# A change to a kernel

A Trainium2 kernel in raw Bass. Each change is traced through the code before it is run; then its result is given, and at the end why.

## The inputs

From the reference program:

~~~python
kernel_name = 'mk_decoder_preln_d1_seqx_r8_259a26'
~~~

The reference program's inputs, by name, type and shape:

~~~text
x: float32 [32, 64, 256]
ctx_2048: float32 [32, 64, 256]
L0_attn_Wq: float32 [256, 256]
L0_attn_Wk: float32 [256, 256]
L0_attn_Wv: float32 [256, 256]
L0_attn_Wo: float32 [256, 256]
L0_xattn_Wq: float32 [256, 256]
L0_xattn_bq: float32 [256]
L0_xattn_Wkv: float32 [256, 512]
L0_xattn_bkv: float32 [512]
L0_xattn_Wp: float32 [256, 256]
L0_xattn_bp: float32 [256]
L0_ffn_gate: float32 [8, 256]
L0_ffn_expert_bias: float32 [8]
L0_ffn_w1: float32 [8, 128, 256]
L0_ffn_w2: float32 [8, 256, 128]
L0_ffn_w3: float32 [8, 128, 256]
L0_ffn_shared_w1: float32 [128, 256]
L0_ffn_shared_w2: float32 [256, 128]
L0_ffn_shared_w3: float32 [128, 256]
~~~

## The kernel

This version passes the check below. Parts that the changes do not touch are left out, as marked.

~~~python
from contextlib import ExitStack
import numpy as np
import concourse.bass as bass
from concourse import mybir
F32 = mybir.dt.float32
BF16 = mybir.dt.bfloat16
F16 = mybir.dt.float16
U8 = mybir.dt.uint8
U16 = mybir.dt.uint16
ALU = mybir.AluOpType
ACT = mybir.ActivationFunctionType
AX = mybir.AxisListType
P = 128
D = 256
C = D // P
H = 16
HD = D // H
G = 4
E = 8
EG = 4
F = 128
NTOK = 32 * 64
T = NTOK // P
SEQ = 64
KEYS = 512
HALF = NTOK // 2
RING = 4
LAG = 4
EPS = 1e-5
LN255 = float(np.log(255.0))
MAGIC = 1.5 * 2.0 ** 23
FLOOR = 1e-8
BIG = 1e30
class Tile:
    def __init__(self, idx, least, par):
        self.idx, self.least, self.par = idx, least, par
    def __add__(self, n):
        return Tile(self.idx + n, self.least + n, (self.par + n) % 2)
    def starts(self):
        return isinstance(self.idx, int) and self.idx == 0
    def exists(self):
        return not isinstance(self.idx, int) or 0 <= self.idx < T
    def starts(self):
        return isinstance(self.idx, int) and self.idx == 0
    def exists(self):
        return not isinstance(self.idx, int) or 0 <= self.idx < T
    def count(self, n, extra=0):
        return self.idx * n + extra
    def due(self, n, extra=0):
        if isinstance(self.idx, int):
            return self.idx * n + extra if self.idx * n + extra > 0 else None
        assert self.least * n + extra > 0
        return self.idx * n + extra
    def pairs(self, n, extra=0):
        return (self.idx - self.par) * (n // 2) + extra
def over_tiles(eng, body, end=T - 2):
    for t in (0, 1):
        body(Tile(t, t, t % 2))
    with eng.Fori(2, end - 1, 2) as t:
        body(Tile(t, 2, 0))
        body(Tile(t + 1, 3, 1))
    for t in range(end, T + 1):
        body(Tile(t, t, t % 2))
def layer_kernel(nc, a):
    with ExitStack() as ctx:
        def sb(name, shape, dt=F32):
            return ctx.enter_context(nc.sbuf_tensor(name, shape, dt))
        def sem(name):
            return ctx.enter_context(nc.semaphore(name))
# ... lines 70 to 74 left out
        ones_row = sb("ones_row", [1, P])
# ... lines 76 to 83 left out
        b_k = sb("b_k", [1, D])
        b_v = sb("b_v", [P, C])
        w_p = sb("w_p", [P, C, D])
        b_p = sb("b_p", [1, D])
        w_gate = sb("w_gate", [P, C, E])
        b_expert = sb("b_expert", [P, E])
        w_s1 = sb("w_s1", [P, C, F])
# ... lines 91 to 111 left out
        cond_t = score[:, 0:2, :]
# ... lines 113 to 120 left out
        x_in = sb("x_in", [P, 2, D])
        x_one = sb("x_one", [P, 2, D])
        x_two = sb("x_two", [P, D])
# ... lines 124 to 152 left out
        xo_t = sb("xo_t", [P, C, P])
# ... lines 154 to 165 left out
        ps_score = ctx.enter_context(nc.psum_tensor("ps_score", [P, 2, 2, KEYS], F32))
        ps_pv = ctx.enter_context(nc.psum_tensor("ps_pv", [P, 512], F32))
        bank = {n: ctx.enter_context(nc.psum_tensor(f"ps_{n}", [P, 512], F32)) for n in (5, 6, 7)}
        bank_bf = {n: bank[n][:, :].bitcast(BF16) for n in bank}
        qkv_loaded = sem("qkv_loaded")
        kv_loaded = sem("kv_loaded")
        w_loaded = sem("w_loaded")
        stage_loaded = sem("stage_loaded")
        stage_cast = sem("stage_cast")
        const_made = sem("const_made")
# ... lines 176 to 200 left out
        ln_done = [sem(f"ln_done{i}") for i in range(3)]
# ... lines 202 to 204 left out
        qkv_kept = sem("qkv_kept")
# ... lines 206 to 214 left out
        ho_kept = sem("ho_kept")
        ho_projected = sem("ho_projected")
        one_done = sem("one_done")
        xq_made = sem("xq_made")
        q_chain = sem("q_chain")
        q_turned = sem("q_turned")
        q_kept = sem("q_kept")
# ... lines 222 to 224 left out
        xo_projected = sem("xo_projected")
        two_done = sem("two_done")
# ... lines 227 to 240 left out
        settled = sem("settled")
# ... lines 242 to 247 left out
        def _(sp):
            def load_x(t):
                if (due := (t + -1).due(1)) is not None:
                    sp.wait_ge(one_done, due)
                    sp.sem_inc(settled, 1)
                sp.dma_start(x_in[:, t.par, :], a["x"][bass.ds(t.idx, 1)].rearrange("o p d -> (o p) d")
                             ).then_inc(x_loaded[t.par], 16)
            load_x(Tile(0, 0, 0))
            for buf, name in ((ident, "ident"), (w_qkv, "w_qkv"), (rope_cos, "rope_cos"), (rope_sin, "rope_sin")):
                sp.dma_start(buf[:], a[name]).then_inc(qkv_loaded, 16)
            for c in range(C):
                sp.dma_start(cond_t[:, c, :], a["cond_t"][c]).then_inc(kv_loaded, 16)
            for buf, name in ((w_kv, "w_kv"), (b_k, "b_k"), (b_v, "b_v")):
                sp.dma_start(buf[:], a[name]).then_inc(kv_loaded, 16)
            for buf, name in ((w_o, "w_o"), (w_xq, "w_xq"), (b_xq, "b_xq"), (w_p, "w_p"),
                              (b_p, "b_p"), (w_gate, "w_gate"), (b_expert, "b_expert"),
                              (descending, "descending"), (w_s1, "w_s1"), (w_s3, "w_s3"),
                              (w_s2, "w_s2")):
                sp.dma_start(buf[:], a[name]).then_inc(w_loaded, 16)
            load_x(Tile(1, 1, 1))
            for n, name in enumerate(("w_1", "w_3", "w_2")):
# ... lines 269 to 271 left out
            def store(t):
                sp.wait_ge(out_done, t.count(1, 1))
                sp.sem_inc(settled, 1)
                sp.dma_start(a["out"][bass.ds(t.idx, 1)].rearrange("o p d -> (o p) d"), x_out[:]
                             ).then_inc(stored, 16)
            def body(t):
                for h in range(H):
                    if h == 9 and (t + 3).exists():
                        load_x(t + 3)
                    if t.exists():
                        sp.wait_ge(prob_ready, t.count(H, h + 1))
                        sp.sem_inc(settled, 1)
                        if (due := t.due(H, h - RING + 1)) is not None:
                            sp.wait_ge(pv_done, due)
                            sp.sem_inc(settled, 1)
                        sp.dma_start_transpose(prob_t[:, h % RING], prob[:, h % RING, :]
                                               ).then_inc(prob_turned[h % RING], 16)
                    if h == 1 and (t + -2).exists():
                        store(t + -2)
            load_x(Tile(2, 2, 0))
            sp.wait_ge(v_turned, T // 4)
            sp.wait_ge(stage_cast, 3)
            over_tiles(sp, body, end=T - 4)
            store(Tile(T - 1, T - 1, (T - 1) % 2))
            sp.wait_ge(stored, 16 * T)
        @block.gpsimd
        def _(pool):
# ... lines 299 to 320 left out
                pool.tensor_scalar(shift[:, kind:kind + 1], mean_var[:, kind, 0:1],
                                   rstd[:, kind:kind + 1], -1.0, ALU.mult, ALU.mult
                    ).then_inc(ln_scaled[kind], 1)
            def rope(t):
                pool.wait_ge(qkv_kept, t.count(2, 2))
                pool.sem_inc(settled, 1)
                if (due := t.due(8)) is not None:
# ... lines 328 to 352 left out
            def score_products(j, t):
                if j == 0:
                    pool.wait_ge(rope_done, t.count(4, 4))
                    pool.sem_inc(settled, 1)
                q = qk_rot[:, 0:H, :].rearrange("p (g j) d -> p g j d", g=G)[:, :, j, :]
                k = qk_rot[:, H:2 * H, :]
                fold(j, t, q.unsqueeze(2).to_broadcast([P, G, H, HD]),
                     k.unsqueeze(1).to_broadcast([P, G, H, HD]))
            def value_products(j, t):
                if j == 0:
                    pool.wait_ge(hs_exped, t.count(1, 1))
                    pool.sem_inc(settled, 1)
                pr = hs_exp[:, G * j:G * j + G, :]
                v = v_tok[:].rearrange("p t d -> p d t")
                fold(G + j, t, pr.unsqueeze(2).to_broadcast([P, G, HD, H]),
                     v.unsqueeze(1).to_broadcast([P, G, HD, H]))
            def body(t):
                a, n, m = t + 2, t + 1, t + -1
                for h in range(H):
                    if a.exists() and h == 0:
                        ln_scale(0, a)
                    if n.exists() and h == 0:
                        value_products(3, n)
                    if a.exists():
                        if h == 3:
                            rope(a)
                        if 5 <= h < 9:
                            score_products(h - 5, a)
                        if h >= 13:
                            value_products(h - 13, a)
                    if m.exists() and h == 6:
                        ln_scale(2, m)
                    if n.exists() and h == 7:
                        ln_scale(1, n)
            first, second = Tile(0, 0, 0), Tile(1, 1, 1)
            ln_scale(0, first)
            rope(first)
            for j in range(G):
                score_products(j, first)
            for j in range(G):
                value_products(j, first)
                if j == 2:
                    ln_scale(0, second)
            pool.wait_ge(k_split, T // 2)
            pool.memset(prob[:, 2:4], 1024.0).then_inc(prob_set, 1)
            rope(second)
            ln_scale(1, first)
            for j in range(G):
                score_products(j, second)
            for j in range(G - 1):
                value_products(j, second)
            over_tiles(pool, body)
        @block.scalar
        def _(act):
# ... lines 407 to 447 left out
            def ln_apply(kind, x, t):
                act.wait_ge(ln_scaled[kind], t.count(3, 3))
                if (due := t.due(1)) is not None:
                    act.wait_ge(ln_turned[kind], due)
                act.activation(normed[:, kind, :], x, ACT.Identity, bias=shift[:, kind:kind + 1],
                               scale=rstd[:, kind:kind + 1]).then_inc(ln_done[kind], 1)
            def ln_keep(kind, t):
                act.wait_ge(ln_turned[kind], t.count(1, 1))
                if (due := t.due((2, 1, 1)[kind])) is not None:
                    act.wait_ge((qkv_made, xq_made, gate_made)[kind], due)
                act.copy(normed_t[:, kind].rearrange("p c q -> p (c q)"), bank[5][:, 0:D]).then_inc(ln_kept[kind], 1)
# ... lines 459 to 468 left out
            def head_exp(t):
                act.wait_ge(hs_shift, t.count(2, 2))
                if (due := t.due(2)) is not None:
                    act.wait_ge(hs_summed, due)
                if (due := t.due(8)) is not None:
                    act.wait_ge(multiplied, due)
                act.activation(hs_exp[:], hs[:], ACT.Exp, scale=HD ** -0.5).then_inc(hs_exped, 1)
            def keep_ho(t):
                act.wait_ge(ho_turned, t.count(1, 1))
                if (due := t.due(1)) is not None:
                    act.wait_ge(ho_projected, due)
                act.copy(ho_t[:].rearrange("p c q -> p (c q)"), bank[5][:, 0:D]).then_inc(ho_kept, 1)
            def keep_queries(t):
                act.wait_ge(q_turned, t.count(1, 1))
                if (due := (t + -1).due(2 * H)) is not None:
                    act.wait_ge(score_made, due)
                act.copy(queries[:, t.par].rearrange("p a q -> p (a q)"), bank_bf[5]).then_inc(q_kept, 1)
# ... lines 486 to 503 left out
            def gate_and_shared(t):
                act.wait_ge(gate_made, t.count(1, 1))
                if (due := t.due(13)) is not None:
                    act.wait_ge(gate_chain, due)
                act.activation(gate_exp[:], bank[7][:, 0:E], ACT.Exp, scale=-1.0).then_inc(gate_exped, 1)
                if (due := t.due(2)) is not None:
                    act.wait_ge(shared_chain, due)
                act.activation(shared_tanh[:], bank[7][:, P:2 * P], ACT.Tanh, scale=0.5).then_inc(shared_tanhed, 1)
            def route(i, t):
                act.wait_ge(gate_chain, t.count(13, 13))
                act.wait_ge(ln_done[2], t.count(1, 1))
                if (due := t.due(2)) is not None:
                    act.wait_ge(routed_turned, due)
                for e in range(EG * i, EG * i + EG):
                    act.activation(routed[:, e, :], normed[:, 2, :], ACT.Copy, scale=routed_gate[:, e:e + 1]
                                   ).then_inc(routed_done, 1)
            def keep_routed(i, t):
                act.wait_ge(routed_turned, t.count(2, i + 1))
                if (due := t.due(2)) is not None:
                    act.wait_ge(hidden_made, due)
                act.copy(routed_t[:, EG * i:EG * i + EG].rearrange("p e c q -> p (e c q)"), bank_bf[6 + i]
                         ).then_inc(routed_kept, 1)
            def hidden_tanh(i, t):
                act.wait_ge(hidden_made, t.count(2, i + 1))
                if (due := t.due(4, 2 * i)) is not None:
                    act.wait_ge(hidden_chain, due)
                act.activation(tanh[:].rearrange("p e q -> p (e q)"), bank[(5, 7)[i]][:, :], ACT.Tanh, scale=0.5
                               ).then_inc(hidden_tanhed, 1)
            def body(t):
                a, n, m = t + 2, t + 1, t + -1
                for h in range(H):
                    if a.exists():
                        if h == 1:
                            ln_apply(0, x_in[:, a.par, :], a)
                        if h == 2:
                            ln_keep(0, a)
                        if h in (4, 5):
                            keep_qkv(h - 4, a)
                    if m.exists() and h == 4:
                        keep_xo(m)
                    if n.exists() and h == 6:
                        keep_ho(n)
                    if m.exists():
                        if h == 7:
                            ln_apply(2, x_two[:], m)
                        if h == 8:
                            ln_keep(2, m)
                        if h == 9:
                            gate_and_shared(m)
                    if n.exists():
                        if h == 9:
                            ln_apply(1, x_one[:, n.par, :], n)
                        if h == 10:
                            ln_keep(1, n)
                    if a.exists() and h == 13:
                        head_exp(a)
                    if m.exists() and h in (10, 11):
                        route(h - 10, m)
                    if n.exists() and h == 12:
                        keep_queries(n)
                    if m.exists():
                        if h in (12, 13):
                            keep_routed(h - 12, m)
                        if h in (13, 14):
                            hidden_tanh(h - 13, m)
                    if t.exists():
                        exp_head(h, t)
            first, second = Tile(0, 0, 0), Tile(1, 1, 1)
            ln_apply(0, x_in[:, 0, :], first)
            ln_keep(0, first)
            keep_qkv(0, first)
            keep_qkv(1, first)
            act.wait_ge(kv_loaded, 16 * 5)
            for u in range(T // 2 + 2):
                if u == 4:
                    head_exp(first)
                if u == 9:
                    ln_apply(0, x_in[:, 1, :], second)
                keys_and_values(u)
            ln_keep(0, second)
            keep_qkv(0, second)
            keep_qkv(1, second)
            keep_ho(first)
            for w in range(T // 4):
                keep_values(w)
            ln_apply(1, x_one[:, 0, :], first)
            ln_keep(1, first)
            keep_queries(first)
            head_exp(second)
            over_tiles(act, body)
        @block.vector
        def _(dve):
# ... lines 596 to 639 left out
            def value_maxima(c):
                dve.wait_ge(vt_kept, T // 4 * (c + 1))
                dve.tensor_reduce(v_max[:, c:c + 1], v_t[:, c, :], AX.X, ALU.max, apply_absolute_value=True
                                  ).then_inc(v_chain, 1)
# ... lines 644 to 659 left out
            def cast_experts(i):
                dve.wait_ge(stage_loaded, 16 * (i + 1))
                w = (w_1, w_3, w_2)[i]
                dve.tensor_copy(w[:].rearrange("p e c f -> p e (c f)") if i < 2 else w[:], w_stage
                                ).then_inc(stage_cast, 1)
# ... lines 665 to 668 left out
            def ln_stats(kind, x, t):
                if (due := t.due(3)) is not None:
                    dve.wait_ge(ln_scaled[kind], due)
                dve.bn_stats(stats[:, kind, :], x).then_inc(ln_stat[kind], 1)
                dve.wait_ge(ln_stat[kind], t.count(2, 1))
                dve.sem_inc(settled, 1)
                dve.bn_aggr(mean_var[:, kind, :], stats[:, kind, :]).then_inc(ln_stat[kind], 1)
            def reduce_scores(j, t):
                dve.wait_ge(fold_done, t.count(8, j + 1))
                if j == 0:
                    if (due := t.due(1)) is not None:
                        dve.wait_ge(hs_exped, due)
                dve.tensor_reduce(hs[:, G * j:G * j + G, :], folded[:, j % 2], AX.X, ALU.add).then_inc(reduced, 1)
            def shift_scores(t):
                dve.wait_ge(reduced, t.count(8, 4))
                dve.tensor_reduce(hs_max[:], hs[:], AX.X, ALU.max).then_inc(hs_shift, 1)
                dve.wait_ge(hs_shift, t.count(2, 1))
                dve.tensor_tensor(hs[:], hs[:], over(hs_max[:], H), ALU.subtract
                    ).then_inc(hs_shift, 1)
            def sum_scores(t):
                dve.wait_ge(hs_exped, t.count(1, 1))
                dve.tensor_reduce(hs_sum[:], hs_exp[:], AX.X, ALU.add).then_inc(hs_summed, 1)
                dve.wait_ge(hs_summed, t.count(2, 1))
                dve.reciprocal(hs_inv[:], hs_sum[:]).then_inc(hs_summed, 1)
            def reduce_values(j, t):
                dve.wait_ge(fold_done, t.count(8, G + j + 1))
                if j == 0:
                    if (due := t.due(1)) is not None:
                        dve.wait_ge(ho_done, due)
                dve.tensor_reduce(ho[:, G * j:G * j + G, :], folded[:, j % 2], AX.X, ALU.add).then_inc(reduced, 1)
            def norm_ho(t):
                dve.wait_ge(reduced, t.count(8, 8))
                dve.wait_ge(hs_summed, t.count(2, 2))
                if (due := t.due(1)) is not None:
                    dve.wait_ge(ho_turned, due)
                dve.tensor_tensor(ho_n[:], ho[:], over(hs_inv[:], HD), ALU.mult).then_inc(ho_done, 1)
# ... lines 705 to 757 left out
            def cross_norm(t):
                dve.wait_ge(prob_ready, t.count(H, H))
                dve.wait_ge(pv_done, t.count(H, H))
                dve.reciprocal(sum_inv[:], prob_sum[:, t.par, :]).then_inc(xo_done, 1)
                dve.wait_ge(xo_done, t.count(2, 1))
                if (due := t.due(1)) is not None:
                    dve.wait_ge(xo_turned, due)
                dve.tensor_tensor(xo[:], heads(ps_pv[:, 0:D]), over(sum_inv[:], HD), ALU.mult
                    ).then_inc(xo_done, 1)
            def add_two(t):
                dve.wait_ge(xo_projected, t.count(1, 1))
                dve.wait_ge(one_done, t.count(1, 1))
                if (due := t.due(1)) is not None:
                    dve.wait_ge(out_done, due)
                if (due := t.due(1)) is not None:
                    dve.wait_ge(ln_done[2], due)
                dve.tensor_tensor(x_two[:], x_one[:, t.par, :], bank[6][:, 0:D], ALU.add).then_inc(two_done, 1)
# ... lines 775 to 824 left out
            def expert_hidden(i, t):
                dve.wait_ge(hidden_tanhed, t.count(2, i + 1))
                if (due := t.due(1)) is not None:
                    dve.wait_ge(moe_made, due)
                if (due := t.due(4, 2 * i)) is not None:
                    dve.wait_ge(hidden_chain, due)
                flat = lambda b: b.rearrange("p e q -> p (e q)")
                silu_mul(t, hidden_chain, 4, 2 * i, flat(expert_h[:, EG * i:EG * i + EG]), flat(tanh[:]),
                         bank[(5, 7)[i]][:, :], bank[(6, 5)[i]][:, :])
            def add_out(t):
                dve.wait_ge(moe_made, t.count(1, 1))
                if (due := t.due(16)) is not None:
                    dve.wait_ge(stored, due)
                dve.tensor_tensor(x_out[:], x_two[:], bank[6][:, 0:D], ALU.add).then_inc(out_done, 1)
            def loaded(t):
                dve.wait_ge(x_loaded[t.par], t.pairs(16, 16))
            def body(t):
                a, n, m = t + 2, t + 1, t + -1
                for h in range(H):
                    if t.exists():
                        keep_scores(h, t)
                    if a.exists() and h == 0:
                        loaded(a)
                        ln_stats(0, x_in[:, a.par, :], a)
                    if n.exists():
                        if h < 3:
                            reduce_values(h + 1, n)
                        if h == 2:
                            norm_ho(n)
                    if m.exists():
                        if h == 3:
                            cross_norm(m)
                        if h == 6:
                            add_two(m)
                            dve.wait_ge(two_done, m.count(1, 1))
                            ln_stats(2, x_two[:], m)
                    if n.exists() and h == 7:
                        add_one(n)
                        dve.wait_ge(one_done, n.count(1, 1))
                        ln_stats(1, x_one[:, n.par, :], n)
                    if a.exists():
                        if h in (8, 9, 10, 12):
                            reduce_scores((8, 9, 10, 12).index(h), a)
                        if h == 12:
                            shift_scores(a)
                    if m.exists() and h == 9:
                        choose(m)
                    if m.exists() and h == 10:
                        shared_hidden(m)
                    if n.exists() and h == 11:
                        quantise_queries(n)
                    if a.exists():
                        if h == 13:
                            sum_scores(a)
                        if h == 15:
                            reduce_values(0, a)
                    if m.exists():
                        if h in (13, 14):
                            expert_hidden(h - 13, m)
                        if h == 15:
                            add_out(m)
            first, second = Tile(0, 0, 0), Tile(1, 1, 1)
            loaded(first)
            ln_stats(0, x_in[:, 0, :], first)
            for u in range(T // 2 + 2):
# ... lines 890 to 899 left out
                    sum_scores(first)
                if u == 5:
                    value_maxima(0)
                if 5 <= u < 9:
                    reduce_values(u - 5, first)
                if u == 6:
                    cast_experts(0)
                if u == 7:
                    loaded(second)
                    ln_stats(0, x_in[:, 1, :], second)
                if u == 8:
                    norm_ho(first)
                    value_maxima(1)
# ... lines 913 to 917 left out
            quantise_queries(first)
            cast_experts(2)
            add_values()
            for j in range(G):
                reduce_scores(j, second)
            shift_scores(second)
            sum_scores(second)
            reduce_values(0, second)
            over_tiles(dve, body)
        @block.tensor
        def _(pe):
            def product_chunks(out, lhs, rhs, start=True, stop=True):
                for c in range(C):
                    mm = pe.matmul(out, lhs[c], rhs[c], start=start and c == 0, stop=stop and c == C - 1)
                return mm
# ... lines 933 to 986 left out
            def ln_turn(kind, t):
                pe.wait_ge(ln_done[kind], t.count(1, 1))
                turn_two(bank[5], normed[:, kind, :]).then_inc(ln_turned[kind], 1)
# ... lines 990 to 1000 left out
            def ho_turn(t):
                pe.wait_ge(ho_done, t.count(1, 1))
                turn_two(bank[5], ho_n[:].rearrange("p h d -> p (h d)")).then_inc(ho_turned, 1)
            def ho_project(t):
                pe.wait_ge(ho_kept, t.count(1, 1))
                if (t + 1).exists():
                    pe.wait_ge(qkv_kept, (t + 1).count(2, 2))
                product_chunks(bank[7][:, 0:D], [ho_t[:, c, :] for c in range(C)], [w_o[:, c, :] for c in range(C)]
                               ).then_inc(ho_projected, 1)
            def xq(t):
                pe.wait_ge(ln_kept[1], t.count(1, 1))
                if (due := (t + -1).due(1)) is not None:
                    pe.wait_ge(two_done, due)
                product_chunks(bank[6][:, 0:D], [normed_t[:, 1, c, :] for c in range(C)],
                               [w_xq[:, c, :] for c in range(C)], stop=False)
                pe.matmul(bank[6][:, 0:D], ones_row[:], b_xq[:], start=False, stop=True).then_inc(xq_made, 1)
            def q_turn(t):
                pe.wait_ge(q_chain, t.count(6, 6))
                for j in range(H // 2):
                    mm = pe.transpose(bank_bf[5][:, P * j:P * j + P],
                                      q_parts[:, 2 * j:2 * j + 2].rearrange("p h a d -> p (h a d)"), ident_bf[:])
                mm.then_inc(q_turned, 1)
# ... lines 1023 to 1050 left out
            def xo_project(t):
                pe.wait_ge(xo_kept, t.count(1, 1))
                if (t + 3).exists():
                    pe.wait_ge(qkv_kept, (t + 3).count(2, 2))
                if (due := t.due(1)) is not None:
                    pe.wait_ge(out_done, due)
                product_chunks(bank[6][:, 0:D], [xo_t[:, c, :] for c in range(C)], [w_p[:, c, :] for c in range(C)],
                               stop=False)
                pe.matmul(bank[6][:, 0:D], ones_row[:], b_p[:], start=False, stop=True).then_inc(xo_projected, 1)
            def gate_and_shared(t):
                pe.wait_ge(ln_kept[2], t.count(1, 1))
                if (t + 2).exists():
                    pe.wait_ge(one_done, (t + 2).count(1, 1))
                xt = [normed_t[:, 2, c, :] for c in range(C)]
                product_chunks(bank[7][:, 0:E], xt, [w_gate[:, c, :] for c in range(C)])
                product_chunks(bank[7][:, P:2 * P], [w_s1[:, c, :] for c in range(C)], xt)
                product_chunks(bank[7][:, 2 * P:3 * P], [w_s3[:, c, :] for c in range(C)], xt).then_inc(gate_made, 1)
# ... lines 1068 to 1091 left out
            def experts_out(t):
                pe.wait_ge(hidden_chain, t.count(4, 4))
                out = bank[6][:, 0:D]
                pe.matmul(out, shared_h[:], w_s2[:], start=True, stop=False)
                for e in range(E):
                    mm = pe.matmul(out, expert_h[:, e, :], w_2[:, e, :], start=False, stop=(e == E - 1))
                mm.then_inc(moe_made, 1)
            def body(t):
                a, n, m = t + 2, t + 1, t + -1
                for h in range(H):
                    if t.starts() and h == 0:
                        pe.wait_ge(keys_ready, T)
# ... lines 1104 to 1112 left out
                        times_values(H + h - LAG, m)
                    if t.exists():
                        scores(h, 1, t)
                    if a.exists():
                        if h == 2:
                            ln_turn(0, a)
                        if h in (3, 4, 5):
                            qkv(h - 3, a)
                    if m.exists():
                        if h == 4:
                            xo_turn(m)
                        if h == 6:
                            xo_project(m)
                    if n.exists():
                        if h == 6:
                            ho_turn(n)
                        if h == 7:
                            ho_project(n)
                    if m.exists():
                        if h == 8:
                            ln_turn(2, m)
                        if h == 9:
                            gate_and_shared(m)
                    if n.exists():
                        if h == 10:
                            ln_turn(1, n)
                        if h == 11:
                            xq(n)
                        if h == 12:
                            q_turn(n)
                    if m.exists():
                        if h in (12, 13):
                            routed_turn(h - 12, m)
                        if h in (13, 14):
                            experts(h - 13, m)
                        if h == 15:
                            experts_out(m)
            first, second = Tile(0, 0, 0), Tile(1, 1, 1)
            ln_turn(0, first)
            for i in range(3):
                qkv(i, first)
            pe.wait_ge(kv_loaded, 16 * 5)
            for u in range(T // 2 + 2):
                keys_and_values(u)
            ln_turn(0, second)
            for i in range(3):
                qkv(i, second)
            pe.wait_ge(w_loaded, 16 * 11)
            ho_turn(first)
            ho_project(first)
            for w in range(T // 4):
                turn_values(w)
            ln_turn(1, first)
            xq(first)
            q_turn(first)
            over_tiles(pe, body)
def kernel(x, ctx_2048, L0_attn_Wq, L0_attn_Wk, L0_attn_Wv, L0_attn_Wo, L0_xattn_Wq, L0_xattn_bq,
# ... lines 1170 to 1173 left out
    def chunked(w):
        return np.asarray(w).reshape(C, P, -1).transpose(1, 0, 2)
# ... lines 1176 to 1181 left out
    sin = np.stack([-np.sin(ang), np.sin(ang)], axis=2).reshape(P, HD).astype(np.float32)
    arrays = {
        "x": np.asarray(x).reshape(T, P, D),
        "cond_t": np.asarray(ctx_2048).reshape(NTOK, C, P).transpose(1, 2, 0),
        "w_qkv": chunked(np.concatenate([np.asarray(w).T for w in (L0_attn_Wq, L0_attn_Wk, L0_attn_Wv)], axis=1)),
        "w_o": chunked(np.asarray(L0_attn_Wo).T),
        "w_xq": chunked(L0_xattn_Wq),
        "b_xq": np.asarray(L0_xattn_bq).reshape(1, D),
        "w_kv": chunked(L0_xattn_Wkv),
        "b_k": np.asarray(L0_xattn_bkv)[:D].reshape(1, D),
        "b_v": np.asarray(L0_xattn_bkv)[D:].reshape(C, P).T,
        "w_p": chunked(L0_xattn_Wp),
        "b_p": np.asarray(L0_xattn_bp).reshape(1, D),
        "w_gate": chunked(np.asarray(L0_ffn_gate).T),
        "b_expert": np.broadcast_to(np.asarray(L0_ffn_expert_bias).reshape(1, E), (P, E)),
        "w_1": experts_in(L0_ffn_w1),
# ... lines 1198 to 1209 left out
    aps = {n: nc.dram_tensor(f"in_{n}", v.shape, F32, kind="ExternalInput").ap() for n, v in arrays.items()}
    aps["out"] = nc.dram_tensor("out_0", (T, P, D), F32, kind="ExternalOutput").ap()
# ... lines 1212 to 1215 left out
~~~

## The check

Each version is built for the chip and then run in the instruction-level simulator with its race detector on. The run must end, and the outputs must be finite and agree with the reference within bounds. A version can fail by a data race, a semaphore race, a deadlock, NaN or inf, wrong values, a read of memory that it has not written, or a refusal by the build. The simulator fills memory that was never written with NaN and refuses most reads of bytes that still belong to an earlier tile.

## Change 1, to the kernel above

~~~diff
--- before.py
+++ after.py
@@ -53,13 +53,13 @@
         return self.idx * n + extra
     def pairs(self, n, extra=0):
         return (self.idx - self.par) * (n // 2) + extra
-def over_tiles(eng, body, end=T - 2):
-    for t in (0, 1):
+def over_tiles(eng, body):
+    for t in range(3):
         body(Tile(t, t, t % 2))
-    with eng.Fori(2, end - 1, 2) as t:
-        body(Tile(t, 2, 0))
-        body(Tile(t + 1, 3, 1))
-    for t in range(end, T + 1):
+    with eng.Fori(3, T - 4, 2) as t:
+        body(Tile(t, 3, 1))
+        body(Tile(t + 1, 4, 0))
+    for t in range(T - 3, T + 2):
         body(Tile(t, t, t % 2))
 def layer_kernel(nc, a):
     with ExitStack() as ctx:
@@ -84,7 +84,7 @@
         b_k = sb("b_k", [1, D])
         b_v = sb("b_v", [P, C])
         w_p = sb("w_p", [P, C, D])
-        b_p = sb("b_p", [1, D])
+        b_p = sb("b_p", [P, D])
         w_gate = sb("w_gate", [P, C, E])
         b_expert = sb("b_expert", [P, E])
         w_s1 = sb("w_s1", [P, C, F])
@@ -169,6 +169,7 @@
         bank_bf = {n: bank[n][:, :].bitcast(BF16) for n in bank}
         qkv_loaded = sem("qkv_loaded")
         kv_loaded = sem("kv_loaded")
+        cond_loaded = [sem(f"cond_loaded{i}") for i in range(T // 4)]
         w_loaded = sem("w_loaded")
         stage_loaded = sem("stage_loaded")
         stage_cast = sem("stage_cast")
@@ -215,6 +216,7 @@
         ho_kept = sem("ho_kept")
         ho_projected = sem("ho_projected")
         one_done = sem("one_done")
+        bias_added = sem("bias_added")
         xq_made = sem("xq_made")
         q_chain = sem("q_chain")
         q_turned = sem("q_turned")
@@ -255,10 +257,10 @@
             load_x(Tile(0, 0, 0))
             for buf, name in ((ident, "ident"), (w_qkv, "w_qkv"), (rope_cos, "rope_cos"), (rope_sin, "rope_sin")):
                 sp.dma_start(buf[:], a[name]).then_inc(qkv_loaded, 16)
-            for c in range(C):
-                sp.dma_start(cond_t[:, c, :], a["cond_t"][c]).then_inc(kv_loaded, 16)
             for buf, name in ((w_kv, "w_kv"), (b_k, "b_k"), (b_v, "b_v")):
                 sp.dma_start(buf[:], a[name]).then_inc(kv_loaded, 16)
+            for q in range(T // 4):
+                sp.dma_start(cond_t[:, :, KEYS * q:KEYS * q + KEYS], a["cond_t"][q]).then_inc(cond_loaded[q], 16)
             for buf, name in ((w_o, "w_o"), (w_xq, "w_xq"), (b_xq, "b_xq"), (w_p, "w_p"),
                               (b_p, "b_p"), (w_gate, "w_gate"), (b_expert, "b_expert"),
                               (descending, "descending"), (w_s1, "w_s1"), (w_s3, "w_s3"),
@@ -286,13 +288,12 @@
                             sp.sem_inc(settled, 1)
                         sp.dma_start_transpose(prob_t[:, h % RING], prob[:, h % RING, :]
                                                ).then_inc(prob_turned[h % RING], 16)
-                    if h == 1 and (t + -2).exists():
+                    if h == 2 and (t + -2).exists():
                         store(t + -2)
             load_x(Tile(2, 2, 0))
             sp.wait_ge(v_turned, T // 4)
             sp.wait_ge(stage_cast, 3)
-            over_tiles(sp, body, end=T - 4)
-            store(Tile(T - 1, T - 1, (T - 1) % 2))
+            over_tiles(sp, body)
             sp.wait_ge(stored, 16 * T)
         @block.gpsimd
         def _(pool):
@@ -321,6 +322,10 @@
                 pool.tensor_scalar(shift[:, kind:kind + 1], mean_var[:, kind, 0:1],
                                    rstd[:, kind:kind + 1], -1.0, ALU.mult, ALU.mult
                     ).then_inc(ln_scaled[kind], 1)
+            def add_bias(t):
+                pool.wait_ge(ln_done[1], t.count(1, 1))
+                pool.sem_inc(settled, 1)
+                pool.tensor_tensor(x_one[:, t.par, :], x_one[:, t.par, :], b_p[:], ALU.add).then_inc(bias_added, 1)
             def rope(t):
                 pool.wait_ge(qkv_kept, t.count(2, 2))
                 pool.sem_inc(settled, 1)
@@ -369,21 +374,23 @@
             def body(t):
                 a, n, m = t + 2, t + 1, t + -1
                 for h in range(H):
-                    if a.exists() and h == 0:
+                    if a.exists() and h == 0 and not t.starts():
                         ln_scale(0, a)
-                    if n.exists() and h == 0:
-                        value_products(3, n)
-                    if a.exists():
-                        if h == 3:
-                            rope(a)
-                        if 5 <= h < 9:
-                            score_products(h - 5, a)
-                        if h >= 13:
-                            value_products(h - 13, a)
-                    if m.exists() and h == 6:
+                    if n.exists() and h in (0, 1):
+                        value_products(h + 2, n)
+                    if a.exists() and h == 3:
+                        rope(a)
+                    if m.exists() and h == 4:
                         ln_scale(2, m)
-                    if n.exists() and h == 7:
-                        ln_scale(1, n)
+                    if a.exists() and 5 <= h < 9:
+                        score_products(h - 5, a)
+                    if n.exists():
+                        if h == (7 if t.starts() else 6):
+                            ln_scale(1, n)
+                        if h == 9:
+                            add_bias(n)
+                    if a.exists() and h >= 14:
+                        value_products(h - 14, a)
             first, second = Tile(0, 0, 0), Tile(1, 1, 1)
             ln_scale(0, first)
             rope(first)
@@ -391,15 +398,18 @@
                 score_products(j, first)
             for j in range(G):
                 value_products(j, first)
-                if j == 2:
+                if j == 1:
                     ln_scale(0, second)
             pool.wait_ge(k_split, T // 2)
             pool.memset(prob[:, 2:4], 1024.0).then_inc(prob_set, 1)
+            ln_scale(1, first)
+            pool.wait_ge(w_loaded, 16 * 11)
             rope(second)
-            ln_scale(1, first)
+            add_bias(first)
             for j in range(G):
                 score_products(j, second)
-            for j in range(G - 1):
+            ln_scale(0, Tile(2, 2, 0))
+            for j in range(2):
                 value_products(j, second)
             over_tiles(pool, body)
         @block.scalar
@@ -530,8 +540,13 @@
                 act.activation(tanh[:].rearrange("p e q -> p (e q)"), bank[(5, 7)[i]][:, :], ACT.Tanh, scale=0.5
                                ).then_inc(hidden_tanhed, 1)
             def body(t):
-                a, n, m = t + 2, t + 1, t + -1
+                a, n, m, o = t + 2, t + 1, t + -1, t + -2
+                late = 2 if t.starts() else 0
                 for h in range(H):
+                    if o.exists() and h == 0:
+                        hidden_tanh(1, o)
+                    if t.starts() and h == 3:
+                        head_exp(n)
                     if a.exists():
                         if h == 1:
                             ln_apply(0, x_in[:, a.par, :], a)
@@ -539,33 +554,32 @@
                             ln_keep(0, a)
                         if h in (4, 5):
                             keep_qkv(h - 4, a)
-                    if m.exists() and h == 4:
+                    if m.exists() and h == 5:
                         keep_xo(m)
-                    if n.exists() and h == 6:
+                    if n.exists() and h == 7 + late:
                         keep_ho(n)
                     if m.exists():
-                        if h == 7:
+                        if h == 8:
                             ln_apply(2, x_two[:], m)
-                        if h == 8:
+                        if h == 9:
                             ln_keep(2, m)
-                        if h == 9:
+                        if h == 10:
                             gate_and_shared(m)
                     if n.exists():
-                        if h == 9:
+                        if h == 10 + late:
                             ln_apply(1, x_one[:, n.par, :], n)
-                        if h == 10:
+                        if h == 11 + late:
                             ln_keep(1, n)
-                    if a.exists() and h == 13:
+                    if m.exists() and h in (11, 12):
+                        route(h - 11, m)
+                    if n.exists() and h == 13 + late:
+                        keep_queries(n)
+                    if m.exists() and h in (13, 14):
+                        keep_routed(h - 13, m)
+                    if a.exists() and h == 14:
                         head_exp(a)
-                    if m.exists() and h in (10, 11):
-                        route(h - 10, m)
-                    if n.exists() and h == 12:
-                        keep_queries(n)
-                    if m.exists():
-                        if h in (12, 13):
-                            keep_routed(h - 12, m)
-                        if h in (13, 14):
-                            hidden_tanh(h - 13, m)
+                    if m.exists() and h == 15:
+                        hidden_tanh(0, m)
                     if t.exists():
                         exp_head(h, t)
             first, second = Tile(0, 0, 0), Tile(1, 1, 1)
@@ -573,23 +587,22 @@
             ln_keep(0, first)
             keep_qkv(0, first)
             keep_qkv(1, first)
-            act.wait_ge(kv_loaded, 16 * 5)
+            act.wait_ge(kv_loaded, 16 * 3)
             for u in range(T // 2 + 2):
                 if u == 4:
                     head_exp(first)
-                if u == 9:
+                if u == T // 2:
                     ln_apply(0, x_in[:, 1, :], second)
                 keys_and_values(u)
+            keep_ho(first)
             ln_keep(0, second)
-            keep_qkv(0, second)
-            keep_qkv(1, second)
-            keep_ho(first)
             for w in range(T // 4):
                 keep_values(w)
             ln_apply(1, x_one[:, 0, :], first)
+            keep_qkv(0, second)
+            keep_qkv(1, second)
             ln_keep(1, first)
             keep_queries(first)
-            head_exp(second)
             over_tiles(act, body)
         @block.vector
         def _(dve):
@@ -766,7 +779,7 @@
                     ).then_inc(xo_done, 1)
             def add_two(t):
                 dve.wait_ge(xo_projected, t.count(1, 1))
-                dve.wait_ge(one_done, t.count(1, 1))
+                dve.wait_ge(bias_added, t.count(1, 1))
                 if (due := t.due(1)) is not None:
                     dve.wait_ge(out_done, due)
                 if (due := t.due(1)) is not None:
@@ -839,50 +852,63 @@
             def loaded(t):
                 dve.wait_ge(x_loaded[t.par], t.pairs(16, 16))
             def body(t):
-                a, n, m = t + 2, t + 1, t + -1
+                a, n, m, o = t + 2, t + 1, t + -1, t + -2
+                late = 2 if t.starts() else 0
                 for h in range(H):
                     if t.exists():
                         keep_scores(h, t)
                     if a.exists() and h == 0:
                         loaded(a)
                         ln_stats(0, x_in[:, a.par, :], a)
-                    if n.exists():
-                        if h < 3:
-                            reduce_values(h + 1, n)
-                        if h == 2:
+                    if t.starts():
+                        if h < 2:
+                            reduce_scores(2 * h, n)
+                            reduce_scores(2 * h + 1, n)
+                        if h == 1:
+                            shift_scores(n)
+                        if h == 3:
+                            sum_scores(n)
+                        if 5 <= h < 9:
+                            reduce_values(h - 5, n)
+                        if h == 8:
                             norm_ho(n)
-                    if m.exists():
+                    if o.exists():
+                        if h == 0:
+                            expert_hidden(1, o)
+                        if h == 1:
+                            add_out(o)
+                    if m.exists() and h == 3:
+                        cross_norm(m)
+                    if n.exists() and not t.starts():
+                        if 1 <= h < 4:
+                            reduce_values(h, n)
                         if h == 3:
-                            cross_norm(m)
-                        if h == 6:
-                            add_two(m)
-                            dve.wait_ge(two_done, m.count(1, 1))
-                            ln_stats(2, x_two[:], m)
-                    if n.exists() and h == 7:
+                            norm_ho(n)
+                    if m.exists() and h == 6:
+                        add_two(m)
+                        dve.wait_ge(two_done, m.count(1, 1))
+                        ln_stats(2, x_two[:], m)
+                    if n.exists() and h == 8 + late:
                         add_one(n)
                         dve.wait_ge(one_done, n.count(1, 1))
                         ln_stats(1, x_one[:, n.par, :], n)
-                    if a.exists():
-                        if h in (8, 9, 10, 12):
-                            reduce_scores((8, 9, 10, 12).index(h), a)
-                        if h == 12:
-                            shift_scores(a)
-                    if m.exists() and h == 9:
+                    if a.exists() and h in (8, 9, 11, 13):
+                        reduce_scores((8, 9, 11, 13).index(h), a)
+                    if m.exists() and h == 10:
                         choose(m)
-                    if m.exists() and h == 10:
+                    if m.exists() and h == 11:
                         shared_hidden(m)
-                    if n.exists() and h == 11:
+                    if n.exists() and h == 12 + late:
                         quantise_queries(n)
                     if a.exists():
                         if h == 13:
+                            shift_scores(a)
+                        if h == 14:
                             sum_scores(a)
                         if h == 15:
                             reduce_values(0, a)
-                    if m.exists():
-                        if h in (13, 14):
-                            expert_hidden(h - 13, m)
-                        if h == 15:
-                            add_out(m)
+                    if m.exists() and h == 15:
+                        expert_hidden(0, m)
             first, second = Tile(0, 0, 0), Tile(1, 1, 1)
             loaded(first)
             ln_stats(0, x_in[:, 0, :], first)
@@ -900,13 +926,12 @@
                     sum_scores(first)
                 if u == 5:
                     value_maxima(0)
+                    loaded(second)
+                    ln_stats(0, x_in[:, 1, :], second)
                 if 5 <= u < 9:
                     reduce_values(u - 5, first)
                 if u == 6:
                     cast_experts(0)
-                if u == 7:
-                    loaded(second)
-                    ln_stats(0, x_in[:, 1, :], second)
                 if u == 8:
                     norm_ho(first)
                     value_maxima(1)
@@ -918,11 +943,6 @@
             quantise_queries(first)
             cast_experts(2)
             add_values()
-            for j in range(G):
-                reduce_scores(j, second)
-            shift_scores(second)
-            sum_scores(second)
-            reduce_values(0, second)
             over_tiles(dve, body)
         @block.tensor
         def _(pe):
@@ -1003,7 +1023,9 @@
                 turn_two(bank[5], ho_n[:].rearrange("p h d -> p (h d)")).then_inc(ho_turned, 1)
             def ho_project(t):
                 pe.wait_ge(ho_kept, t.count(1, 1))
-                if (t + 1).exists():
+                if t.starts():
+                    pe.wait_ge(qkv_kept, 2)
+                elif (t + 1).exists():
                     pe.wait_ge(qkv_kept, (t + 1).count(2, 2))
                 product_chunks(bank[7][:, 0:D], [ho_t[:, c, :] for c in range(C)], [w_o[:, c, :] for c in range(C)]
                                ).then_inc(ho_projected, 1)
@@ -1054,9 +1076,8 @@
                     pe.wait_ge(qkv_kept, (t + 3).count(2, 2))
                 if (due := t.due(1)) is not None:
                     pe.wait_ge(out_done, due)
-                product_chunks(bank[6][:, 0:D], [xo_t[:, c, :] for c in range(C)], [w_p[:, c, :] for c in range(C)],
-                               stop=False)
-                pe.matmul(bank[6][:, 0:D], ones_row[:], b_p[:], start=False, stop=True).then_inc(xo_projected, 1)
+                product_chunks(bank[6][:, 0:D], [xo_t[:, c, :] for c in range(C)], [w_p[:, c, :] for c in range(C)]
+                               ).then_inc(xo_projected, 1)
             def gate_and_shared(t):
                 pe.wait_ge(ln_kept[2], t.count(1, 1))
                 if (t + 2).exists():
@@ -1097,7 +1118,8 @@
                     mm = pe.matmul(out, expert_h[:, e, :], w_2[:, e, :], start=False, stop=(e == E - 1))
                 mm.then_inc(moe_made, 1)
             def body(t):
-                a, n, m = t + 2, t + 1, t + -1
+                a, n, m, o = t + 2, t + 1, t + -1, t + -2
+                late = 2 if t.starts() else 0
                 for h in range(H):
                     if t.starts() and h == 0:
                         pe.wait_ge(keys_ready, T)
@@ -1113,55 +1135,61 @@
                         times_values(H + h - LAG, m)
                     if t.exists():
                         scores(h, 1, t)
+                    if o.exists():
+                        if h == 0:
+                            experts(1, o)
+                        if h == 1:
+                            experts_out(o)
                     if a.exists():
                         if h == 2:
                             ln_turn(0, a)
                         if h in (3, 4, 5):
                             qkv(h - 3, a)
                     if m.exists():
-                        if h == 4:
+                        if h == 5:
                             xo_turn(m)
                         if h == 6:
                             xo_project(m)
                     if n.exists():
-                        if h == 6:
+                        if h == 7 + late:
                             ho_turn(n)
-                        if h == 7:
+                        if h == 8 + late:
                             ho_project(n)
                     if m.exists():
-                        if h == 8:
+                        if h == 9:
                             ln_turn(2, m)
-                        if h == 9:
+                        if h == 10:
                             gate_and_shared(m)
                     if n.exists():
-                        if h == 10:
+                        if h == 11 + late:
                             ln_turn(1, n)
-                        if h == 11:
+                        if h == 12 + late:
                             xq(n)
-                        if h == 12:
+                        if h == 13 + late:
                             q_turn(n)
                     if m.exists():
-                        if h in (12, 13):
-                            routed_turn(h - 12, m)
                         if h in (13, 14):
-                            experts(h - 13, m)
+                            routed_turn(h - 13, m)
                         if h == 15:
-                            experts_out(m)
+                            experts(0, m)
             first, second = Tile(0, 0, 0), Tile(1, 1, 1)
             ln_turn(0, first)
             for i in range(3):
                 qkv(i, first)
-            pe.wait_ge(kv_loaded, 16 * 5)
+            pe.wait_ge(kv_loaded, 16 * 3)
             for u in range(T // 2 + 2):
+                if u < T // 4:
+                    pe.wait_ge(cond_loaded[u], 16)
                 keys_and_values(u)
-            ln_turn(0, second)
-            for i in range(3):
-                qkv(i, second)
             pe.wait_ge(w_loaded, 16 * 11)
             ho_turn(first)
             ho_project(first)
+            ln_turn(0, second)
             for w in range(T // 4):
                 turn_values(w)
+            pe.wait_ge(one_done, 1)
+            for i in range(3):
+                qkv(i, second)
             ln_turn(1, first)
             xq(first)
             q_turn(first)
@@ -1182,7 +1210,7 @@
     sin = np.stack([-np.sin(ang), np.sin(ang)], axis=2).reshape(P, HD).astype(np.float32)
     arrays = {
         "x": np.asarray(x).reshape(T, P, D),
-        "cond_t": np.asarray(ctx_2048).reshape(NTOK, C, P).transpose(1, 2, 0),
+        "cond_t": np.asarray(ctx_2048).reshape(T // 4, KEYS, C, P).transpose(0, 3, 2, 1),
         "w_qkv": chunked(np.concatenate([np.asarray(w).T for w in (L0_attn_Wq, L0_attn_Wk, L0_attn_Wv)], axis=1)),
         "w_o": chunked(np.asarray(L0_attn_Wo).T),
         "w_xq": chunked(L0_xattn_Wq),
@@ -1191,7 +1219,7 @@
         "b_k": np.asarray(L0_xattn_bkv)[:D].reshape(1, D),
         "b_v": np.asarray(L0_xattn_bkv)[D:].reshape(C, P).T,
         "w_p": chunked(L0_xattn_Wp),
-        "b_p": np.asarray(L0_xattn_bp).reshape(1, D),
+        "b_p": np.broadcast_to(np.asarray(L0_xattn_bp).reshape(1, D), (P, D)),
         "w_gate": chunked(np.asarray(L0_ffn_gate).T),
         "b_expert": np.broadcast_to(np.asarray(L0_ffn_expert_bias).reshape(1, E), (P, E)),
         "w_1": experts_in(L0_ffn_w1),
~~~

### Trace

1. Hunks, in order.
- `over_tiles`: tiles 0..2, `Fori(3, T - 4, 2)`, tail 13..17.
- `b_p` becomes [P, D].
- New semaphores `cond_loaded[0..3]` and `bias_added`.
- SP: `kv_loaded` now gets 3 DMAs, `cond_t` comes in quarters, and the store sits at h 2.
- Pool: `add_bias`, `ln_scale` and `value_products` slots move.
- ACT: the second half of the experts goes to `o = t - 2`, `late` shifts apply at tile 0, and the prologue is reordered.
- DVE: the same moves, with tile 1's scores and values pulled into body 0; `add_two` waits on `bias_added`.
- PE: `experts(1, o)` and `experts_out(o)` go into the next body, `ho_project` has a special first wait, the bias matmul is dropped, and the prologue is reordered.
- Host: layouts of `cond_t` and `b_p`.

2. Loop range. T = 16. The old `Fori(2, 13, 2)` with tail 14..16 shows an exclusive end. The new one gives 3, 5, 7, 9, 11, so bodies 3..12, then 13..17. The largest `t + 3` in the loop is 15, which exists. The parities 1 and 0 match. The smallest `least` is 3 - 2 = 1 for `o`, and `due` then asserts 1*n > 0. Body 17 has only `o` = 15. SP stores 0..15, with `store(15)` in body 17, so `stored` reaches 256.

3. Host shapes. `reshape(4, 512, C, P).transpose(0, 3, 2, 1)` is (4, 128, 2, 512). The destination `cond_t[:, :, KEYS*q:...]` is [128, 2, 512], with partitions in dim 0. `b_p` costs the same bytes per partition, and its broadcast has shape (128, 256). Both fit.

4. DMA counts. `kv_loaded` ends at 48, and both printed waits ask 48. `w_loaded` has eleven DMAs, and Pool and PE wait 176. PE waits `cond_loaded[u]` for u < 4 before unit u. Eight value windows (`vt_kept` reaches 4 per chunk) suggest window u % 4 in unit u, and key pair u lies in quarter u // 2. The body of `keys_and_values` is left out, so its indexing is not seen.

5. Bias move. `add_one(n)` writes `x_one[n.par]`, ACT's `ln_apply(1, n)` reads it, and `add_bias` waits `ln_done[1] >= n + 1` before rewriting it in place. Is it still read by the norm afterwards? `ln_done[1]` is the increment of that very read, and the statistics precede it. `add_two` waits `bias_added >= m + 1`. `add_one` two tiles later follows that `add_two` on DVE. `b_p` is ready by Pool's 176 wait. The operands are SBUF fp32, legal for Pool, and each core touches its own partitions.

6. Pool prologue. `ln_scale(1, first)` is now before `rope(second)`. `rope(second)` needs `qkv_kept` 4. ACT gives that after `ln_apply(1, first)`, which needs `ln_scale(1, first)`, already issued. PE's `qkv(second)` needs `one_done` 1, from DVE's prologue. No cycle there. `ln_scale(0, second)` after value product 1 needs DVE's statistics at u = 5, which stand before `reduce_values(0)`; ACT needs them at u = 8.

7. Body 0, tile 1. DVE does `ln_stats(0, 2)`, then scores 0 and 1 at h 0, scores 2 and 3 with the shift at h 1. Pool's four score products feed these reductions, and the `ln_scale(0, 2)` after them is fed by `ln_stats(0, 2)`. ACT's `head_exp(1)` at h 3 feeds Pool's value products 0, 1; DVE's `sum_scores` at h 3 follows. Value products 2, 3 wait for DVE reductions at h 5 and h 6. Does ACT's `keep_qkv(1, 2)` at h 5, if it waits for `v_tok` to be free, close a circle? DVE must get through at most `keep_scores` 5 and 6; ACT has then issued `exp_head(4)`. With at least two score slots this moves, since slot reuse at head 6 needs head 4. The waits of `keep_scores` and `keep_qkv` are left out, so no cycle can be shown.

8. Body 0, late part. PE `ho_turn` h 9, `ho_project` h 10 (waits `qkv_kept` 6, given at ACT h 5), DVE `add_one(1)` h 10, Pool `ln_scale(1)` waits for that, ACT `ln_apply(1)` h 12, PE `ln_turn(1)` h 13, `xq` h 14, `quantise_queries` DVE h 14, `q_turn` h 15, `keep_queries` h 15. SP at h 9 waits `one_done` 2 before transposing head 9. DVE h 10 reuses score slots freed by `exp_head` 5 and 6, and what it waits for needs transposes only up to 6, which SP has issued by then, so that advances.

9. Middle trip, t = 5 (a 7, n 6, m 4, o 3). Bank 5: `experts(1, 3)`, then `experts_out(3)` waits `hidden_chain` 16, then `ln_turn(0, 7)`, `xo_turn(4)`, `ho_turn(6)` after `xo_kept`, `ln_turn(2, 4)` after `ho_kept`, `ln_turn(1, 6)` after `ln_kept[2]`, `q_turn(6)`. ACT's `keep_queries(6)` precedes `keep_routed(0, 4)`, so `experts(0, 4)` finds bank 5 read out if it waits for the routed copies. Bank 7: `qkv(7)` follows the `hidden_chain` wait, `ho_project(6)` waits `qkv_kept` 16, and the gate waits `one_done` 7.

10. Bank 6 on the same trip. `experts_out(3)` writes it at PE h 1, and `add_out(3)` reads it at DVE h 1. `qkv(7)` then follows at h 3..5, and `xo_project`'s wait on `qkv_kept` implies that it uses bank 6. Formerly `add_out(3)` stood before `ln_stats(0, 7)` on DVE; now it stands after. If `qkv` relied on that chain, the read would be unordered against the write. If it waits `out_done` for tile a - 4, the count 4 is unchanged and closes it. The lines of `qkv` are left out; nothing printed shows the wait missing. `xo_project(4)` itself waits `out_done` 4, which is met.

11. `x_two` and `x_out`. `add_two(4)` waits `out_done` 4, so `add_out(3)` has read `x_two`. `add_out(3)` waits `stored` 48, and `store(3)` follows at SP h 2. `expert_hidden(0, 4)` waits `moe_made` 4, given at PE h 1.

12. PE prologue. `ho_turn(first)` now comes straight after the key units. It waits `ho_done`, and `ho_project` waits `ho_kept` and `qkv_kept` 2. `ln_turn(0, second)` in bank 5 is therefore after `keep_ho`. `turn_values` follows without a printed wait for `ln_kept[0]`; its bank is left out. `qkv(second)` in bank 7 is covered by `one_done` 1. `xq(first)` in bank 6 waits `ln_kept[1]`, which ACT gives after both `keep_qkv(second)` copies.

13. Waits on ACT against DVE and Pool in steady state: Pool `ln_scale(2, m)` h 4 waits DVE h 6, whose value reductions need only Pool h 0 and 1. Pool `ln_scale(1, n)` h 6 waits DVE h 8, where `add_one` stands before `reduce_scores(0)`. ACT `head_exp(a)` h 14 waits the DVE shift at h 13. ACT `hidden_tanh(1, o)` h 0 waits PE h 0, which needs DVE h 15 of the previous body. All go backwards or resolve.

14. Weighing. No printed line shows a fault. The riskiest new printed access is Pool's in-place write of `x_one`, closed by `pool.wait_ge(ln_done[1], t.count(1, 1))` and by `dve.wait_ge(bias_added, t.count(1, 1))`. What remains is bank 6 or bank 5 reuse through `qkv` and `turn_values`, which would be a race if their unseen waits leaned on the old order. The forecast is a pass.

Verdict before the run: it passes the check (chance of passing: 70 in 100).

### Result

The version passed the check.

## Why change 1 passed

A near version deadlocked:

~~~text
DeadlockException: Deadlock detected!
simulate(): machine quiescent with 22 timeline(s) still parked — deadlock:
  core 0 I-1031: parked on SemWait { wait: SyncWait { sync_type: semaphore, id: 159, ant_name: Some("hs_exped"), wait_mode: sem_ge_imm, wait_value: Some(2), wait_reg: None }, receive_overhead_ns: 8 }
  core 0 I-2041: parked on SemWait { wait: SyncWait { sync_type: semaphore, id: 140, ant_name: Some("ln_scaled0"), wait_mode: sem_ge_imm, wait_value: Some(9), wait_reg: None }, receive_overhead_ns: 4 }
[cut]
~~~

From that version to this one:

~~~diff
--- before.py
+++ after.py
@@ -375,5 +375,5 @@
                 a, n, m = t + 2, t + 1, t + -1
                 for h in range(H):
-                    if a.exists() and h == 0:
+                    if a.exists() and h == 0 and not t.starts():
                         ln_scale(0, a)
                     if n.exists() and h in (0, 1):
@@ -409,4 +409,5 @@
             for j in range(G):
                 score_products(j, second)
+            ln_scale(0, Tile(2, 2, 0))
             for j in range(2):
                 value_products(j, second)
~~~

The tightest place is tile 1's softmax, which now runs inside body 0. Pool's prologue calls `value_products(0, second)`, which waits `hs_exped` 2. ACT gives that count in `head_exp(n)` at h 3 of body 0. ACT first passes `ln_apply(0, x_in[:, a.par, :], a)` at h 1 with a = 2, where `ln_scaled[kind]` must reach 2*3 + 3 = 9. Only Pool's `ln_scale(0, ...)` for tile 2 can raise it that far.

The near version left that call in body 0, behind the value products. Pool stood at `hs_exped` 2 and ACT at `ln_scaled0` 9, the two waits in the message. Each needed an instruction queued behind the other's wait.

Here `ln_scale(0, Tile(2, 2, 0))` comes before the `for j in range(2)` loop, and `not t.starts()` keeps body 0 from issuing it a second time. Its statistics come from `ln_stats(0, x_in[:, a.par, :], a)` at DVE h 0, ahead of tile 1's reductions. Besides the load of tile 2, its printed wait on another engine is `ln_scaled[0]` 6; the waits of `keep_scores(0, t)` before it are left out. SP's `load_x(Tile(2, 2, 0))` precedes its bodies.

The deciding rule, from code and message: each engine takes its waits in program order, so a producer behind a wait cannot satisfy what that wait depends on.

The trace in hindsight. The forecast was right. Step 7 comes nearest: it puts `ln_scale(0, 2)` after the score products and `head_exp(1)` at h 3 before the value products. It never sets ACT's h 1 wait, `ln_scaled[0]` 9, ahead of that exp, so the cycle that the order avoids goes unnamed, and step 14 ranks `x_one` as riskiest instead.

Step 2 is false in "shows an exclusive end": `Fori(2, 13, 2)` yields 2 to 12 whether 13 is included or not, and `Fori(3, 12, 2)` likewise ends at 11.

Step 4's window order is a guess. Steps 7, 9, 10 and 12 leave waits or banks of `keep_scores`, `keep_qkv`, `experts`, `qkv` and `turn_values` to unseen lines. The pass settles those doubts for the simulator; a chip was not run.

To carry over. When a stage moves from a prologue into the first pipelined body, list for each engine the waits that stand before the instruction giving each awaited count, and check that no producer of those is queued behind the waiter.
